# A change to a kernel

A Trainium2 kernel in raw Bass. Each change is traced through the code before it is run; then its result is given, and at the end why.

## The inputs

From the reference program:

~~~python
kernel_name = 'mk_decoder_preln_d4_seqx_r8_fec6e7'
~~~

The reference program's inputs, by name, type and shape:

~~~text
x: float32 [8, 256, 128]
ctx_1024: float32 [8, 512, 128]
mask_SxS2_bf1: bool [256, 512]
mask_BxS2_ik0: int32 [8, 512]
L0_attn_w_qkv: float32 [128, 3072]
L0_attn_w_out: float32 [1024, 128]
L0_attn_b_out: float32 [128]
L0_xattn_Wq: float32 [128, 128]
L0_xattn_bq: float32 [128]
L0_xattn_Wk: float32 [128, 128]
L0_xattn_bk: float32 [128]
L0_xattn_Wv: float32 [128, 128]
L0_xattn_bv: float32 [128]
L0_xattn_Wo: float32 [128, 128]
L0_xattn_bo: float32 [128]
L0_ffn_gate_w: float32 [8, 128]
L0_ffn_w13_weight: float32 [8, 512, 128]
L0_ffn_w2_weight: float32 [8, 128, 256]
L1_attn_Wq: float32 [128, 128]
L1_attn_bq: float32 [128]
L1_attn_Wk: float32 [128, 128]
L1_attn_bk: float32 [128]
L1_attn_Wv: float32 [128, 128]
L1_attn_bv: float32 [128]
L1_xattn_Wq: float32 [128, 128]
L1_xattn_bq: float32 [128]
L1_xattn_Wk: float32 [128, 128]
L1_xattn_bk: float32 [128]
L1_xattn_Wv: float32 [128, 128]
L1_xattn_bv: float32 [128]
L1_ffn_W_r: float32 [128, 128]
L1_ffn_W_k: float32 [128, 128]
L1_ffn_W_v: float32 [128, 128]
L1_ffn_mu_r: float32 [128]
L1_ffn_mu_k: float32 [128]
L2_attn_W_qkv: float32 [128, 384]
L2_attn_b_qkv: float32 [384]
L2_attn_W_proj: float32 [128, 128]
L2_attn_b_proj: float32 [128]
L2_xattn_Wq: float32 [128, 128]
L2_xattn_bq: float32 [128]
L2_xattn_Wk: float32 [128, 128]
L2_xattn_bk: float32 [128]
L2_xattn_Wv: float32 [128, 128]
L2_xattn_bv: float32 [128]
L2_xattn_Wo: float32 [128, 128]
L2_xattn_bo: float32 [128]
L2_ffn_clip_x: float32 [1]
L2_ffn_clip_down: float32 [1]
L2_ffn_w_gate: float32 [352, 128]
L2_ffn_w_up: float32 [352, 128]
L2_ffn_w_down: float32 [128, 352]
L3_attn_W_q: float32 [128, 128]
L3_attn_b_q: float32 [128]
L3_attn_W_k: float32 [128, 128]
L3_attn_b_k: float32 [128]
L3_attn_W_v: float32 [128, 128]
L3_attn_b_v: float32 [128]
L3_attn_W_o: float32 [128, 128]
L3_attn_b_o: float32 [128]
L3_xattn_Wq: float32 [128, 128]
L3_xattn_Wk: float32 [128, 128]
L3_xattn_Wv: float32 [128, 128]
L3_xattn_Wo: float32 [128, 128]
L3_xattn_Wg: float32 [128, 128]
L3_xattn_bg: float32 [128]
L3_ffn_qweights: int32 [6, 128, 128]
L3_ffn_scales: float32 [6, 128, 8]
L3_ffn_biases: float32 [6, 128]
L3_ffn_lora_a: float32 [6, 32, 128]
L3_ffn_lora_b: float32 [6, 128, 32]
L3_ffn_ln_gamma: float32 [3, 128]
L3_ffn_ln_beta: float32 [3, 128]
~~~

## The kernel

This version passes the check below. Parts that the changes do not touch are left out, as marked.

~~~python
from contextlib import ExitStack
import numpy as np
import concourse.bass as bass
from concourse import mybir
F32 = mybir.dt.float32
BF16 = mybir.dt.bfloat16
U8 = mybir.dt.uint8
I32 = mybir.dt.int32
ALU = mybir.AluOpType
ACT = mybir.ActivationFunctionType
X = mybir.AxisListType.X
ENG = mybir.EngineType
P = 128
B, S, SC, D = 8, 256, 512, 128
T = B * S
TC = B * SC
NT = 512
H, DH = 16, 8
PAIRS = H // 2
# ... lines 20 to 24 left out
NEG = -1e30
# ... lines 26 to 39 left out
class Signal:
    def __init__(self, ctx, nc, name):
        self.sem = ctx.enter_context(nc.semaphore(name))
        self.base = 0
    def at(self, n):
        return n + self.base
    def advance(self, n):
        self.base += n
class Signals(dict):
    def __init__(self, ctx, nc):
        self.ctx, self.nc = ctx, nc
# ... lines 51 to 53 left out
    def advance(self, **counts):
        for name, n in counts.items():
            self[name].advance(n)
class Core:
    pass
def setup(nc, ctx, io):
    c = Core()
    c.nc, c.io = nc, io
    def sb(name, shape, dt):
        return ctx.enter_context(nc.sbuf_tensor(name, shape, dt))
    c.xT = sb("xT", [P, T], F32)
    c.xn = sb("xn", [P, T], F32)
    c.mean_w = sb("mean_w", [P, P], F32)
    c.ident = sb("ident", [P, P], F32)
    c.ident_b = sb("ident_b", [P, P], BF16)
    c.consts = sb("consts", [P, CONST_W], F32)
    c.mask_b = sb("mask_b", [P, MASK_W], BF16)
    c.q_stack = [sb(f"q_stack{i}", [P, PAIRS, S], BF16) for i in range(2)]
    c.k_stack = [sb(f"k_stack{i}", [P, PAIRS, SC], BF16) for i in range(2)]
    c.v_pad = [sb(f"v_pad{i}", [P, SC // P, H, VW], F32) for i in range(2)]
    c.kmask_b = sb("kmask_b", [PAIRS, B * S], BF16)
    c.arena = sb("arena", [P, ARENA_W], F32)
# ... lines 76 to 79 left out
    c.sig = Signals(ctx, nc)
# ... lines 81 to 92 left out
NS = len(SHIFTS)
SU = 64
PAD = max(SHIFTS)
MASK_W = 2 * SC + 4 * S + 6 * P + 2 * NS * SU + B * SU
ARENA_W = 26 * 1024
class Carver:
    def __init__(self, c, start=0):
        self.c, self.at = c, start
    def f32(self, *shape):
        n = int(np.prod(shape))
        v = self.c.arena[:, self.at:self.at + n]
        self.at += n
        assert self.at <= ARENA_W, self.at
        return fold(v, shape)
    def bf16(self, *shape):
        n = int(np.prod(shape)) // 2
        v = self.c.arena[:, self.at:self.at + n].bitcast(BF16)
        self.at += n
        assert self.at <= ARENA_W, self.at
        return fold(v, shape)
def head_of(i):
    return 2 * (i // 2) + 1 - i % 2
def fold(v, shape):
    if len(shape) == 1:
        return v
    names = "abcdef"[:len(shape)]
    return v.rearrange(f"p ({' '.join(names)}) -> p {' '.join(names)}", **{n: k for n, k in zip(names, shape)})
def pairs(nc, engine, body):
# ... lines 121 to 163 stand in the diff
def norm_variance(c, pe, square, out):
    for j in range(4):
        mm = c_matmul(pe, out[:, j:j + 1], square[:, j * P:(j + 1) * P], c.mean_w[:, 0:1])
    return mm
def norm_spread(c, pe, rstd, out):
    for j in range(4):
        mm = c_matmul(pe, out[:, j * P:(j + 1) * P], rstd[:, j:j + 1].to_broadcast([P, P]), c.ident[:, :])
# ... lines 171 to 182 stand in the diff
        pe.wait_ge(g["ln_square"].sem, g["ln_square"].at(t + 1))
        norm_variance(c, pe, square[:, t, :], ps[:, 6 + t % 2, 0:4]).then_inc(g["ln_var"].sem, 1)
        if t:
            spread(t - 1)
        if follow and t > 1:
            follow(t - 2)
    spread(3)
    if follow:
        follow(2)
        follow(3)
def norm_act(c, act, centred, square, std, follow=None):
    g, ps = c.sig, c.ps
    def deviation(t):
        act.wait_ge(g["ln_var"].sem, g["ln_var"].at(t + 1))
        act.activation(std[:, 4 * t:4 * t + 4], ps[:, 6 + t % 2, 0:4], ACT.Sqrt,
                       bias=c.consts[:, C_EPS:C_EPS + 1]).then_inc(g["ln_std"].sem, 1)
    act.activation(c.small[:, NT:NT + 1], c.consts[:, C_EPS:C_EPS + 1], ACT.Sqrt)
    for t in range(4):
        act.wait_ge(g["ln_centred"].sem, g["ln_centred"].at(t + 1))
        act.activation(square[:, t, :], centred[:, t, :], ACT.Square).then_inc(g["ln_square"].sem, 1)
        if t:
            deviation(t - 1)
    if follow:
        follow(0)
    deviation(3)
    if follow:
        for t in range(1, 4):
            follow(t)
def norm_dve(c, dve, centred, std, rstd, padded=None):
    g, ps = c.sig, c.ps
    def invert(t):
        dve.wait_ge(g["ln_std"].sem, g["ln_std"].at(t + 1))
        dve.reciprocal(rstd[:, 4 * t:4 * t + 4], std[:, 4 * t:4 * t + 4]).then_inc(g["ln_rstd"].sem, 1)
    def scale(t):
        dve.wait_ge(g["ln_spread"].sem, g["ln_spread"].at(t + 1))
        if padded is None:
            mm = dve.tensor_tensor(c.xn[:, t * NT:(t + 1) * NT], centred[:, t, :], ps[:, t, :], ALU.mult)
        else:
            mm = dve.tensor_tensor(padded[:, 2 * t:2 * t + 2, 1:S + 1],
                                   centred[:, t, :].rearrange("p (b s) -> p b s", b=2),
                                   ps[:, t, :].rearrange("p (b s) -> p b s", b=2), ALU.mult)
        mm.then_inc(g["ln_scaled"].sem, 1)
    for t in range(4):
        dve.wait_ge(g["ln_mean"].sem, g["ln_mean"].at(t + 1))
        dve.tensor_tensor(centred[:, t, :], c.xT[:, t * NT:(t + 1) * NT], ps[:, t, :],
# ... lines 228 to 235 left out
def norm_advance(c):
    c.sig.advance(ln_mean=4, ln_centred=4, ln_square=4, ln_var=4, ln_std=4, ln_rstd=4, ln_spread=4, ln_scaled=4)
def norm_buffers(c, cv):
    return cv.f32(4, NT), cv.f32(4, NT), c.small[:, 0:16], c.small[:, 16:32]
def layer_norm(c, padded=None):
    centred, square, std, rstd = norm_buffers(c, Carver(c))
    with c.nc.Block() as block:
        @block.tensor
        def _(pe):
            norm_pe(c, pe, square, rstd)
        @block.scalar
        def _(act):
            norm_act(c, act, centred, square, std)
        @block.vector
# ... lines 250 to 255 stand in the diff
    NB = XI // P
    kexp = [cv.f32(NB, S) for _ in range(2)]
    w = cv.f32(4 * XI + 1)
    wq, wk = w[:, 0:XI], w[:, XI:2 * XI]
    wv, wo = fold(w[:, 2 * XI:3 * XI], (NB, P)), fold(w[:, 3 * XI:4 * XI], (NB, P))
    bo = w[:, 4 * XI:4 * XI + 1]
# ... lines 262 to 275 left out
    SCALE = XDH ** -0.5
    def heads(v):
        return v.rearrange("p (h d) -> p h d", h=XH)
    def steps(engine, body):
        body(0, 0, True, False)
        body(0, 1, True, True)
        with nc.Fori(1, B // 2, 1, engines=[engine]) as it:
# ... lines 283 to 297 stand in the diff
                    pool.wait_ge(g["q_recip"].sem, g["q_recip"].at(s * 2 + t + 1))
                    pool.tensor_tensor(heads(qtok[par][:, t, :]), heads(qtok[par][:, t, :]),
                                       qrec[t].unsqueeze(2).to_broadcast([P, XH, XDH]), ALU.mult).then_inc(g["q_soft"].sem, 1)
            steps(ENG.Pool, step)
        @block.tensor
        def _(pe):
            pe.wait_ge(g["weights_in"].sem, g["weights_in"].at(16))
            def step(it, par, front, back):
# ... lines 306 to 323 left out
                if back:
                    for u in range(4):
# ... lines 326 to 333 left out
                        for j in range(4):
                            mm = pe.transpose(ps[:, 4 + u % 2, j * P:(j + 1) * P],
                                              kexp[prv][:, 4 * q4 + j, t * P:(t + 1) * P], c.ident[:, :])
# ... lines 337 to 406 left out
        def _(dve):
            def step(it, par, front, back):
# ... lines 409 to 425 left out
                def q_sum(t):
                    dve.wait_ge(g["q_exp"].sem, g["q_exp"].at(s * 2 + t + 1))
                    dve.tensor_reduce(qsum[t], heads(qtok[par][:, t, :]), X, ALU.add).then_inc(g["q_sum"].sem, 1)
# ... lines 429 to 443 left out
                if back:
                    dve.wait_ge(g["k_recip"].sem, g["k_recip"].at(s))
                    for u in range(2):
                        dve.wait_ge(g["context"].sem, g["context"].at(b * 2 + u + 1))
                        cb = ps[:, 4 + u, :].rearrange("p (j d) -> p j d", j=4)
                        for r in (slice(0, 64), slice(64, 128)):
# ... lines 450 to 455 left out
                    q_max(0)
                    q_max(1)
                    q_sum(0)
                    q_sum(1)
                if back:
                    dve.wait_ge(g["out_proj"].sem, g["out_proj"].at(s))
                    xb = c.xT[:, bass.ds(b * S, S)]
# ... lines 463 to 470 stand in the diff
                 ("q_soft", 2), ("k_recip", 1)):
        g[n].advance(k * B)
W_Q, W_K, W_V = 0, P, 2 * P
W_BV, W_BQ, W_BK, W_BO = 3 * P, 4 * P, 4 * P + 1, 4 * P + 2
W_O = 4 * P + 4
W_G = W_O + P
W_BG = W_G + P
A_CTX = 8 * NT
A_SUMMED = 0
A_V = A_SUMMED + GROUPS * T
A_REST = A_V + (TC // P) * P
M_X, M_XT = 0, 2 * SC
M_CAUSAL = M_XT + 4 * S
M_SHIFT = M_CAUSAL + 6 * P
M_EARLIER = M_SHIFT + 2 * NS * SU
def wait_counted(c, eng, sem, value):
    if not isinstance(value, int):
        eng.wait_ge(c.sig["loaded"].sem, 64)
    eng.wait_ge(sem, value)
def load_weights(c, eng, slot, name):
    src = c.io[name]
    eng.dma_start(c.att_w[slot][:, 0:src.shape[1]], src).then_inc(c.sig[f"loaded{slot}"].sem, 16)
STORES = 16 * len(PRODUCTS)
def split_parts(c, nk):
    cv = Carver(c, ARENA_W - 3 * (T + B * nk) // 2)
    return cv.bf16(3, T), cv.bf16(3, B * nk)
def store_parts(c, eng, which, nk, t0, t1, sem):
    qpart, kpart = split_parts(c, nk)
    part, scratch, step = (qpart, c.q_scratch, 2 * S) if which == "q" else (kpart, c.k_scratch, 2 * nk)
    at = slice(t0 * step, t1 * step)
    for r, a, count in PRODUCTS:
# ... lines 502 to 505 left out
        eng.dma_start(scratch[:, r:r + count, at], src).then_inc(sem, 16)
def project(c, slot, nk, from_ctx, key_mask):
    nc, g, ps = c.nc, c.sig, c.ps
    w = c.att_w[slot]
    kv_src = c.arena[:, A_CTX:A_CTX + B * nk] if from_ctx else c.xn[:, :]
    rest = fold(c.arena[:, 0:4 * NT], (4, NT))
    qpart, kpart = split_parts(c, nk)
    vt = fold(c.arena[:, A_V:A_REST], (TC // P, P))
# ... lines 514 to 520 left out
    with nc.Block() as block:
        @block.sync
        def _(sp):
            sp.wait_ge(g["parts"].sem, g["parts"].at(PER))
            store_parts(c, sp, "q", nk, 0, 1, g["stored_first"].sem)
            store_parts(c, sp, "k", nk, 0, 1, g["stored_first"].sem)
            sp.wait_ge(g["stored_first"].sem, g["stored_first"].at(2 * STORES))
            for hf in range(2):
                load_stacks(c, sp, 0, hf, 0, 0, nk, 0 if key_mask else None)
        @block.tensor
        def _(pe):
            pe.wait_ge(g[f"loaded{slot}"].sem, g[f"loaded{slot}"].at(16))
# ... lines 533 to 554 left out
        def _(act):
            act.wait_ge(g[f"loaded{slot}"].sem, g[f"loaded{slot}"].at(16))
# ... lines 557 to 569 left out
        def _(dve):
            dve.wait_ge(g[f"loaded{slot}"].sem, g[f"loaded{slot}"].at(16))
            bv = w[:, W_BV:W_BV + P].unsqueeze(1)
            nv = 0
            for n, (x, part, at, u) in enumerate(units):
# ... lines 575 to 578 left out
                dve.scalar_tensor_tensor(rest[:, n % 4, :], ps[:, n % 4, :], w[:, bias:bias + 1],
                                         part[:, at[0], u * NT:(u + 1) * NT], ALU.add, ALU.subtract).then_inc(g["rest"].sem, 1)
# ... lines 581 to 594 left out
        def _(pool):
            for n, (x, part, at, u) in enumerate(units):
                s = slice(u * NT, (u + 1) * NT)
                pool.wait_ge(g["part1"].sem, g["part1"].at(n + 1))
                pool.tensor_tensor(part[:, at[2], s], rest[:, n % 4, :], part[:, at[1], s], ALU.subtract).then_inc(g["parts"].sem, 1)
    n, nv = len(units), NTI * NKU
    g.advance(qk_proj=n, v_proj=nv, part0=n, rest=n, part1=n, parts=n, v_kept=nv, stored_first=2 * STORES)
# ... lines 602 to 604 left out
def load_stacks(c, sp, par, hf, q_at, k_at, nk, key_mask_at=None):
    sem = c.sig[f"stacked{par}{hf}"].sem
    prs = slice(HALF * hf, HALF * hf + HALF)
    for e in range(2):
        for stack, scratch, at, m in ((c.q_stack, c.q_scratch, q_at, S), (c.k_stack, c.k_scratch, k_at, nk)):
            sp.dma_start(stack[par][64 * e:64 * e + ROW_MASK, prs, 0:m],
                         scratch[:, :, bass.ds(at, m)].rearrange("(q e d) r t -> e (d r) q t", e=2, d=DH)[e, :, prs, :]).then_inc(sem, 16)
        if key_mask_at is not None:
            sp.dma_start(c.k_stack[par][64 * e + ROW_MASK:64 * e + ROW_MASK + 1, prs, 0:nk],
                         c.kmask_b[prs, bass.ds(key_mask_at, S)]).then_inc(sem, 16)
class AttendBuffers:
    def __init__(self, c, wide):
# ... lines 617 to 619 left out
        cv = Carver(c, A_REST)
# ... lines 621 to 679 left out
def attend_pool(c, buf, pool, nch, causal=False):
    g = c.sig
    pool.memset(buf.ones, 1.0).then_inc(g["cleared"].sem, 1)
    pool.wait_ge(g["cleared"].sem, g["cleared"].at(1))
# ... lines 684 to 731 left out
def sum_waits(c, pe, grp, b, first, front, ready="probs"):
# ... lines 733 to 741 left out
def attend_wide(c, masked):
# ... lines 743 to 749 left out
    with nc.Block() as block:
        @block.sync
        def _(sp):
            attend_transfers(c, buf, sp, SC, False)
        @block.gpsimd
        def _(pool):
            attend_pool(c, buf, pool, nch)
# ... lines 757 to 864 left out
        def _(dve):
            def step(s):
                par = s % 2
                for n in range(NSCORE):
# ... lines 869 to 872 left out
                    if masked:
                        dve.tensor_tensor_reduce(buf.junk[t], ps[:, t, :], c.mask_b[:, M_X + t * SC:M_X + (t + 1) * SC], 1.0, FLOOR,
                                                 op0=ALU.add, op1=ALU.max, accum_out=out).then_inc(g["maxed"].sem, 1)
# ... lines 876 to 887 left out
    c.sig.advance(row_max=2 * B, cleared=1, scores=nscore * B, stored_q=STORES, stored_k1=STORES, stored_k2=STORES, stored_k3=STORES, maxed=nscore * B, negmax=2 * B, turned=2 * B, turned_out=2 * B,
                  logits=H * B, probs=H * B, summed=GROUPS * B, summed_out0=2 * B, summed_out1=2 * B, v_padded=B, max_rounded=2 * B,
                  max_placed0=32 * B, max_placed1=32 * B,
                  **{f"stacked{i}{j}": 16 * loads * B // 2 for i in range(2) for j in range(2)})
# ... lines 892 to 901 left out
        def _(sp):
            attend_transfers(c, buf, sp, S, key_mask)
        @block.gpsimd
        def _(pool):
            attend_pool(c, buf, pool, nch, True)
# ... lines 907 to 1049 left out
def shift_attention(c, slot, name):
# ... lines 1051 to 1053 left out
    cv = Carver(c)
# ... lines 1055 to 1062 left out
    centred, square, std, rstd = norm_buffers(c, Carver(c, norm_at))
# ... lines 1064 to 1079 left out
        at = PAD + SU * u - 2 * o
# ... lines 1081 to 1087 left out
    with nc.Block() as block:
        @block.sync
        def _(sp):
            load_weights(c, sp, slot, name)
        @block.gpsimd
        def _(pool):
            pool.memset(kp[:, :, 0:PAD], 0.0).then_inc(g["cleared"].sem, 1)
            pool.memset(vp[:, :, 0:PAD], 0.0).then_inc(g["cleared"].sem, 1)
            pool.memset(pick, 0.0).then_inc(g["cleared"].sem, 1)
            pool.wait_ge(g["cleared"].sem, g["cleared"].at(3))
            for j in range(B // 2):
                r = slice(32 * j, 32 * j + 32)
                pool.tensor_copy(pick[r, 2 * j:2 * j + 2, :],
                                 fold(c.consts[r, C_HEAD:C_HEAD + 2 * P], (2, P))).then_inc(g["picks"].sem, 1)
# ... lines 1102 to 1110 left out
            for u in range(NU):
                if u + 2 < NU:
                    multiply(u + 2)
                for p in added_pairs(u):
                    pv = pairs_out[u % 2][:, p, :, :, :]
                    pool.wait_ge(g["weighted"].sem, g["weighted"].at(weighted[u] + npairs(u) + p + 1))
                    pool.tensor_tensor(pv[:, 0, :, :], pv[:, 0, :, :], pv[:, 1, :, :], ALU.add).then_inc(g["added"].sem, 1)
        @block.tensor
        def _(pe):
            def project(t):
                if t == 0:
                    pe.wait_ge(g[f"loaded{slot}"].sem, g[f"loaded{slot}"].at(16))
# ... lines 1123 to 1201 left out
        def _(act):
            def keep(t):
                if t == 0:
                    act.wait_ge(g[f"loaded{slot}"].sem, g[f"loaded{slot}"].at(16))
# ... lines 1206 to 1218 left out
        def _(dve):
# ... lines 1220 to 1238 left out
            def divide(u):
# ... lines 1240 to 1243 left out
                dve.tensor_reduce(tot, e.rearrange("p o m -> p m o"), X, ALU.add).then_inc(g["summed"].sem, 1)
# ... lines 1245 to 1262 left out
            def residual(u):
                dve.wait_ge(g["out_proj"].sem, g["out_proj"].at(u + 1))
                x = fold(c.xT[:, :], (B, S))[:, :, SU * u:SU * (u + 1)]
                dve.scalar_tensor_tensor(x, ps[:, OB, :].rearrange("p (b n) -> p b n", b=B), w[:, BIAS + 3:BIAS + 4], x,
                                         ALU.add, ALU.add).then_inc(g["residual"].sem, 1)
            dve.wait_ge(g["cleared"].sem, g["cleared"].at(3))
# ... lines 1269 to 1288 left out
    g.advance(cleared=3, picks=4, qkv_kept=12, qkv_proj=12, scores=NU, pool_products=pool_products[-1],
              dve_products=dve_products[-1], weighted=weighted[NU], added=added[NU], less_max=NU, normed=NU, own_weighted=NU,
              own_spread=NU, spread=2 * NU, residual=NU, out_proj=NU, probs=NU, max_raw=NU, summed=NU, recip=NU)
    g[f"loaded{slot}"].advance(16)
def combine(c, slot, guard=False, gated=False):
# ... lines 1294 to 1296 left out
    cv = Carver(c, A_REST)
# ... lines 1298 to 1302 left out
    with nc.Block() as block:
# ... lines 1304 to 1345 left out
        def _(act):
            for t in TS:
                act.wait_ge(g["num"].sem, g["num"].at(t + 1))
                act.activation(num[:, t, :], ps[:, 1 + t % 2, :], ACT.Identity).then_inc(g["num_kept"].sem, 1)
            if gated:
                for t in TS:
                    act.wait_ge(g["gate_in"].sem, g["gate_in"].at(t + 1))
                    act.activation(gate[:, t, :], ps[:, 1 + t % 2, :], ACT.Sigmoid, bias=w[:, W_BG:W_BG + 1])\
                       .then_inc(g["gate_out"].sem, 1)
        @block.vector
        def _(dve):
            def add(t):
# ... lines 1358 to 1376 left out
        def _(pool):
            if gated:
                for t in TS:
                    pool.wait_ge(g["quotient"].sem, g["quotient"].at(t + 1))
                    pool.wait_ge(g["gate_out"].sem, g["gate_out"].at(t + 1))
                    pool.tensor_tensor(out[:, t, :], out[:, t, :], gate[:, t, :], ALU.mult).then_inc(g["divided"].sem, 1)
    g.advance(den=1, den_recip=1, num=NTI, num_kept=NTI, den_spread=NTI, quotient=NTI, out_proj=NTI, residual=NTI)
    if gated:
        g.advance(gate_in=NTI, gate_out=NTI, divided=NTI)
    if guard:
        g.advance(den_fixed=1)
TURN_COLS = 5 + 2 * B
class TurnedWeights:
    def __init__(self, c):
        cv = Carver(c, ARENA_W - 2 * B * P)
        self.turned = cv.f32(2, B, P)
        cv = Carver(c, ARENA_W - 2 * B * P - 4 * B * P - 5 * P)
        self.table = cv.f32(2, B, P)
        self.other = cv.f32(2, B, P)
        self.raw = cv.f32(5, P)
        self.cols = c.small[:, 704:704 + TURN_COLS]
        self.bias = [c.small[:, 736 + B * i:736 + B * i + B] for i in range(4)]
def fetch_turned(c, sp):
    g, tw = c.sig, TurnedWeights(c)
    sp.dma_start(tw.raw.rearrange("p a n -> p (a n)"), c.io["w_l1a"]).then_inc(g["turn_in"].sem, 16)
    sp.dma_start(tw.table.rearrange("p a i n -> p (a i n)"), c.io["rope"]).then_inc(g["turn_in"].sem, 16)
# ... lines 1403 to 1418 left out
def batch_attention(c):
    nc, g, ps = c.nc, c.sig, c.ps
    tw = TurnedWeights(c)
    cv = Carver(c)
# ... lines 1423 to 1430 left out
    centred, square, std, rstd = norm_buffers(c, Carver(c, norm_at))
# ... lines 1432 to 1438 left out
        at = slice(SU * u, SU * (u + 1))
# ... lines 1440 to 1442 left out
    with nc.Block() as block:
        @block.gpsimd
        def _(pool):
            pool.memset(kp[:, 0, :], 0.0).then_inc(g["cleared"].sem, 1)
            pool.memset(vp[:, 0, :], 0.0).then_inc(g["cleared"].sem, 1)
            pool.wait_ge(g["cleared"].sem, g["cleared"].at(2))
# ... lines 1449 to 1456 left out
            for u in range(NU):
                if u + 2 < NU:
                    multiply(u + 2)
                for p in range(ADDED):
                    pv = pairs_out[u % 2][p]
                    pool.wait_ge(g["weighted"].sem, g["weighted"].at((2 * u + 1) * NP + p + 1))
                    pool.tensor_tensor(pv[:, 0, :, :], pv[:, 0, :, :], pv[:, 1, :, :], ALU.add).then_inc(g["added"].sem, 1)
# ... lines 1464 to 1559 left out
        def _(dve):
# ... lines 1561 to 1574 left out
            def divide(u):
                e = soft[u % 2]
                dve.wait_ge(g["probs"].sem, g["probs"].at(u + 1))
                dve.tensor_reduce(total, e.rearrange("p o m -> p m o"), X, ALU.add).then_inc(g["summed"].sem, 1)
                dve.wait_ge(g["summed"].sem, g["summed"].at(2 * u + 1))
                dve.tensor_scalar(total, total, 1.0, None, ALU.add).then_inc(g["summed"].sem, 1)
# ... lines 1581 to 1598 left out
            dve.wait_ge(g["cleared"].sem, g["cleared"].at(2))
# ... lines 1600 to 1618 left out
    g.advance(turn_in=48, turn_made=12, cleared=2, qkv_kept=20, qkv_proj=12, scores=NU,
              pool_products=NU * (NP - 1), dve_products=NU, weighted=2 * NU * NP, added=ADDED * NU, less_max=NU, normed=NU,
              spread=2 * NU, residual=NU, out_proj=NU, probs=NU, max_raw=NU, summed=2 * NU, recip=NU)
def wide_head_attention(c, slot):
    nc, g, ps = c.nc, c.sig, c.ps
    w = c.att_w[slot]
    cv = Carver(c)
# ... lines 1626 to 1643 left out
    with nc.Block() as block:
        @block.sync
        def _(sp):
            def body(it):
                for par in range(2):
                    b = it * 2 + par
                    at = b * SC if isinstance(it, int) else sp.snap(b * SC)
                    if not isinstance(it, int):
                        wait_counted(c, sp, g["v_proj"].sem, g["v_proj"].at(b - 1))
                    sp.dma_start(csrc[par][:, :], c.io["ctxT"][:, bass.ds(at, SC)]).then_inc(g[f"src_in{par}"].sem, 16)
            pairs(nc, ENG.SP, body)
        @block.gpsimd
        def _(pool):
            def body(it):
                for par in range(2):
                    b = it * 2 + par
                    if not isinstance(it, int):
                        pool.wait_ge(g["v_proj"].sem, g["v_proj"].at(b - 1))
                    pool.tensor_copy(qsrc[par][:, :], c.xn[:, bass.ds(b * S, S)]).then_inc(g["staged"].sem, 1)
            pairs(nc, ENG.Pool, body)
        @block.tensor
        def _(pe):
            pe.wait_ge(g[f"loaded{slot}"].sem, g[f"loaded{slot}"].at(16))
# ... lines 1667 to 1741 left out
        def _(dve):
            def step(it, par, front, back):
# ... lines 1744 to 1756 left out
                if back:
                    dve.wait_ge(g["summed"].sem, g["summed"].at(s))
                    xb = c.xT[:, bass.ds(b * S, S)]
                    dve.tensor_tensor(xb, ps[:, 7, 0:S], xb, ALU.add).then_inc(g["residual"].sem, 1)
# ... lines 1761 to 1768 left out
    g.advance(staged=B, q_proj=B, k_proj=B, v_proj=B, q_kept=B, k_kept=B, v_kept=B, normed=2 * B, turned=2 * B,
              turned_out=2 * B, probs=2 * B, scores=2 * B, residual=B, summed=B, max_raw=2 * B, maxed=2 * B, recip=2 * B,
              src_in0=16 * B // 2, src_in1=16 * B // 2)
# ... lines 1772 to 1788 left out
def experts(c):
    nc, g, ps = c.nc, c.sig, c.ps
    cv = Carver(c)
# ... lines 1792 to 1811 left out
    with nc.Block() as block:
        @block.sync
        def _(sp):
            sp.dma_start(w[:, 0:NE], c.io["w_moe"][:, 0:NE]).then_inc(g["weights_in"].sem, 16)
            sp.dma_start(esel, c.io["esel"]).then_inc(g["weights_in"].sem, 16)
            sp.dma_start(w[:, NE:], c.io["w_moe"][:, NE:]).then_inc(g["experts_in"].sem, 16)
            fetch_turned(c, sp)
    layer_norm(c)
    with nc.Block() as block:
        @block.gpsimd
        def _(pool):
            pool.wait_ge(g["weights_in"].sem, g["weights_in"].at(32))
            pool.tensor_copy(esel_b, esel)
            turn_weights(c, pool)
            pool.wait_ge(g["experts_in"].sem, g["experts_in"].at(16))
        @block.tensor
        def _(pe):
            pe.wait_ge(g["weights_in"].sem, g["weights_in"].at(32))
            for t in range(TT):
                mm = pe.matmul(ps[:, 0, t * NE:(t + 1) * NE], c.xn[:, t * P:(t + 1) * P], w_gate, start=True, stop=True)
            mm.then_inc(g["scores"].sem, 1)
            pe.wait_ge(g["shares"].sem, g["shares"].at(1))
            for t in range(TT):
                mm = pe.transpose(ps[0:3 * NE, 1 + t // 8, :].bitcast(BF16)[:, t % 8 * P:(t % 8 + 1) * P],
                                  share_parts[:, t, :], c.ident_b[:, :])
            mm.then_inc(g["turned"].sem, 1)
        @block.scalar
        def _(act):
            act.wait_ge(g["maxed"].sem, g["maxed"].at(1))
            act.activation(e, lg, ACT.Exp).then_inc(g["probs"].sem, 1)
        @block.vector
        def _(dve):
            made = [0]
            def link(mm):
                made[0] += 1
                mm.then_inc(g["route_chain"].sem, 1)
                dve.wait_ge(g["route_chain"].sem, g["route_chain"].at(made[0]))
# ... lines 1849 to 1881 left out
    g.advance(weights_in=32, experts_in=16, scores=1, shares=1, turned=1, maxed=1, probs=1, route_chain=route_links[0])
    with nc.Block() as block:
# ... lines 1884 to 1930 left out
        def _(dve):
            def body(t):
# ... lines 1933 to 1942 left out
                dve.tensor_tensor(xt, ps[:, 7, :], xt, ALU.add).then_inc(g["residual"].sem, 1)
            tiles(nc, ENG.DVE, body)
        @block.gpsimd
        def _(pool):
            def body(t):
                first = isinstance(t, int)
                for n in range(U):
                    pool.wait_ge(g["gated"].sem, g["gated"].at(t * U + n + 1))
                    pool.wait_ge(g["share_out"].sem, g["share_out"].at(t * NE + n // 2 + 1))
                    pool.tensor_tensor(acts[n % 4][:, :], gated[n % 2][:, :], share_e[n // 2 % 2][:, :], ALU.mult)\
                        .then_inc(g["act_made"].sem, 1)
            tiles(nc, ENG.Pool, body)
    g.advance(share_in=NE * NTI, share_out=NE * NTI, gate=U * NTI, up=U * NTI, silu=U * NTI, gated=U * NTI,
              act_made=U * NTI, down=NTI, residual=NTI)
def token_shift_ffn(c):
    nc, g, ps = c.nc, c.sig, c.ps
    cv = Carver(c, 2 * 4 * NT)
# ... lines 1960 to 1965 left out
    with nc.Block() as block:
        @block.sync
        def _(sp):
            sp.dma_start(w, c.io["w_shift"]).then_inc(g["weights_in"].sem, 16)
        @block.gpsimd
        def _(pool):
            pool.memset(xpad[:, :, 0:1], 0.0).then_inc(g["cleared"].sem, 1)
    layer_norm(c, padded=xpad)
    with nc.Block() as block:
        @block.gpsimd
        def _(pool):
            for t in TS:
                cur, prev = xpad[:, 2 * t:2 * t + 2, 1:S + 1], xpad[:, 2 * t:2 * t + 2, 0:S]
                pool.tensor_tensor(two(step[:, t, :]), cur, prev, ALU.subtract).then_inc(g["shift_step"].sem, 1)
            for t in TS:
                pool.wait_ge(g["k_relu"].sem, g["k_relu"].at(t + 1))
                pool.tensor_tensor(k2[:, t, :], k[:, t, :], k[:, t, :], ALU.mult).then_inc(g["k_square"].sem, 1)
        @block.vector
        def _(dve):
            dve.wait_ge(g["weights_in"].sem, g["weights_in"].at(16))
# ... lines 1986 to 2000 left out
        def _(pe):
            pe.wait_ge(g["weights_in"].sem, g["weights_in"].at(16))
            for t in TS:
                pe.wait_ge(g["mixed"].sem, g["mixed"].at(t + 1))
                pe.matmul(ps[:, t, :], w[:, P:2 * P], xk[:, t, :], start=True, stop=True).then_inc(g["k_proj"].sem, 1)
                pe.matmul(ps[:, 4 + t, :], w[:, 0:P], xr[:, t, :], start=True, stop=True).then_inc(g["q_proj"].sem, 1)
            for t in TS:
                pe.wait_ge(g["k_square"].sem, g["k_square"].at(t + 1))
                pe.matmul(ps[:, t, :], w[:, 2 * P:3 * P], k2[:, t, :], start=True, stop=True).then_inc(g["down"].sem, 1)
        @block.scalar
        def _(act):
            for t in TS:
                act.wait_ge(g["k_proj"].sem, g["k_proj"].at(t + 1))
                act.activation(k[:, t, :], ps[:, t, :], ACT.Relu).then_inc(g["k_relu"].sem, 1)
                act.wait_ge(g["q_proj"].sem, g["q_proj"].at(t + 1))
                act.activation(r[:, t, :], ps[:, 4 + t, :], ACT.Sigmoid).then_inc(g["r_out"].sem, 1)
    g.advance(weights_in=16, cleared=1, shift_step=NTI, k_relu=NTI, k_square=NTI, mixed=NTI, down=NTI, r_out=NTI,
              gated=NTI, k_proj=NTI, q_proj=NTI)
def quantised_ffn(c):
    nc, g, ps = c.nc, c.sig, c.ps
    cv = Carver(c)
# ... lines 2022 to 2033 left out
    sig = sm[:, 24:26]
# ... lines 2035 to 2052 left out
    def spread_max(pe, which, ready, n):
        pe.wait_ge(ready.sem, ready.at(n))
        pe.transpose(ps[0:1, 7, 0:P], amax[:, which:which + 1], c.ident[:, :]).then_inc(g["max_turned"].sem, 1)
# ... lines 2056 to 2058 left out
    with nc.Block() as block:
        @block.sync
        def _(sp):
            sp.dma_start(w, c.io["w_quant"]).then_inc(g["weights_in"].sem, 16)
            sp.dma_start(clip, c.io["clips"]).then_inc(g["weights_in"].sem, 16)
    layer_norm(c)
    with nc.Block() as block:
        @block.scalar
        def _(act):
            act.wait_ge(g["weights_in"].sem, g["weights_in"].at(32))
            act.activation(sig, clip, ACT.Sigmoid).then_inc(g["clip_sig"].sem, 1)
        @block.vector
        def _(dve):
# ... lines 2072 to 2074 left out
            dve.wait_ge(g["weights_in"].sem, g["weights_in"].at(32))
# ... lines 2076 to 2101 left out
        def _(pe):
            spread_max(pe, 0, g["x_max"], 1)
            pe.wait_ge(g["w_quant"].sem, g["w_quant"].at(1))
            for i in range(3):
                for a in range(NB):
                    mm = pe.transpose(ps[:, i, :].bitcast(BF16)[:, a * P:(a + 1) * P], wq[:, i, a * P:(a + 1) * P],
                                      c.ident_b[:, :])
                mm.then_inc(g["turned"].sem, 1)
    g.advance(quant_chain=chain_n[0], weights_in=32, clip_sig=1, x_max=1, w_quant=1, x_quant=NTI, turned=3)
# ... lines 2111 to 2114 left out
        def _(pe):
            def body(t):
                first = isinstance(t, int)
                x = xq[:, bass.ds(t * NT, NT)]
                for n in range(U):
                    if not first:
                        pe.wait_ge(g["gated"].sem, g["gated"].at((t - 1) * U + n + 1))
                    pe.matmul(ps[:, n, :], wT[:, 0, n * P:(n + 1) * P], x, start=True, stop=True).then_inc(g["gate"].sem, 1)
                    pe.matmul(ps[:, U + n, :], wT[:, 1, n * P:(n + 1) * P], x, start=True, stop=True).then_inc(g["up"].sem, 1)
            tiles(nc, ENG.PE, body)
        @block.scalar
        def _(act):
            def body(t):
                for n in range(U):
                    act.wait_ge(g["gate"].sem, g["gate"].at(t * U + n + 1))
                    act.activation(h[:, n, bass.ds(t * NT, NT)], ps[:, n, :], ACT.Silu, scale=up_scale[:, n:n + 1])\
                       .then_inc(g["silu"].sem, 1)
            tiles(nc, ENG.Activation, body)
# ... lines 2133 to 2145 left out
    g.advance(gate=U * NTI, up=U * NTI, silu=U * NTI, gated=U * NTI, h_max=U * NTI)
    with nc.Block() as block:
        @block.vector
        def _(dve):
            link = linker(dve)
            dve.tensor_reduce(amax[:, 1:2], hmax, X, ALU.max).then_inc(g["x_max"].sem, 1)
            tensor_scale(dve, link, 1)
            dve.tensor_scalar(down_scale, wscale[:, 6:7], scale[:, 1:2], None, ALU.mult).then_inc(g["h_scale"].sem, 1)
        @block.tensor
        def _(pe):
            spread_max(pe, 1, g["x_max"], 1)
    g.advance(quant_chain=chain_n[0], x_max=1, h_scale=1, max_turned=2, max_top=2, max_spread=2)
    magic = c.consts[:, C_MAGIC:C_MAGIC + 1].to_broadcast([P, NT])
    with nc.Block() as block:
        @block.scalar
        def _(act):
            def body(t):
                for n in range(U):
                    hb = h[:, n, bass.ds(t * NT, NT)]
                    act.activation(hb, hb, ACT.Identity, scale=rec[:, 1:2], bias=c.consts[:, C_MAGIC:C_MAGIC + 1])\
                       .then_inc(g["h_rounded"].sem, 1)
            tiles(nc, ENG.Activation, body)
        @block.vector
        def _(dve):
            def body(t):
                for n in range(U):
                    hb = h[:, n, bass.ds(t * NT, NT)]
                    dve.wait_ge(g["h_rounded"].sem, g["h_rounded"].at(t * U + n + 1))
                    dve.tensor_scalar(hb, hb, MAGIC - 128.0, MAGIC + 127.0, ALU.max, ALU.min).then_inc(g["h_clipped"].sem, 1)
                dve.wait_ge(g["down"].sem, g["down"].at(t + 1))
                xt = c.xT[:, bass.ds(t * NT, NT)]
                dve.scalar_tensor_tensor(xt, ps[:, 0, :], down_scale, xt, ALU.mult, ALU.add).then_inc(g["residual"].sem, 1)
            tiles(nc, ENG.DVE, body)
        @block.gpsimd
        def _(pool):
            def body(t):
                for n in range(U):
                    pool.wait_ge(g["h_clipped"].sem, g["h_clipped"].at(t * U + n + 1))
                    pool.tensor_tensor(hq[:, n, bass.ds(t * NT, NT)], h[:, n, bass.ds(t * NT, NT)], magic, ALU.subtract).then_inc(g["h_quant"].sem, 1)
            tiles(nc, ENG.Pool, body)
# ... lines 2186 to 2196 left out
    g.advance(h_rounded=U * NTI, h_clipped=U * NTI, h_quant=U * NTI, down=NTI, residual=NTI)
def lora_ffn(c):
    nc, g, ps = c.nc, c.sig, c.ps
    cv = Carver(c)
# ... lines 2201 to 2208 left out
    std, rstd = c.small[:, 0:16], c.small[:, 16:32]
    TS = range(NTI)
    with nc.Block() as block:
        @block.sync
        def _(sp):
            sp.dma_start(qw.bitcast(I32), c.io["qweights"]).then_inc(g["weights_in"].sem, 16)
            sp.dma_start(qs, c.io["qscales"]).then_inc(g["weights_in"].sem, 16)
            sp.dma_start(lab[0:LR, :, :], c.io["lora"]).then_inc(g["weights_in"].sem, 16)
            sp.dma_start(cols, c.io["lora_cols"]).then_inc(g["weights_in"].sem, 16)
    layer_norm(c)
    with nc.Block() as block:
        @block.vector
        def _(dve):
            dve.wait_ge(g["weights_in"].sem, g["weights_in"].at(64))
            dve.tensor_scalar(y[:, 0:2, :].rearrange("p a n -> p (a n)")[:, 0:NL * P], qw.bitcast(I32), 1.0 / 7.5, -1.0,
                              ALU.mult, ALU.add).then_inc(g["made"].sem, 1)
            dve.wait_ge(g["made"].sem, g["made"].at(1))
            yy = y[:, 0:2, :].rearrange("p a n -> p (a n)")[:, 0:NL * P].rearrange("p (a n) -> p a n", n=LG)
            dve.tensor_tensor(yy, yy, qs.unsqueeze(2).to_broadcast([P, NL * P // LG, LG]), ALU.mult).then_inc(g["made"].sem, 1)
# ... lines 2228 to 2231 left out
        def _(pe):
            pe.wait_ge(g["weights_in"].sem, g["weights_in"].at(64))
            pe.wait_ge(g["made"].sem, g["made"].at(2))
# ... lines 2235 to 2241 left out
    g.advance(weights_in=64, made=2, turned=2)
    with nc.Block() as block:
        @block.tensor
        def _(pe):
            def spread(n, t):
                pe.wait_ge(g["ln_rstd"].sem, g["ln_rstd"].at(n + t + 1))
                norm_spread(c, pe, rstd[:, 4 * t:4 * t + 4], ps[:, 4 + t, :]).then_inc(g["ln_spread"].sem, 1)
            for blk in range(3):
# ... lines 2250 to 2255 left out
                for t in TS:
                    pe.wait_ge(g["y_kept"].sem, g["y_kept"].at(n + t + 1))
                    pe.matmul(ps[:, 4 + t, :], c.mean_w[:, :], y[:, t, :], start=True, stop=True).then_inc(g["ln_mean"].sem, 1)
# ... lines 2259 to 2268 left out
        def _(act):
            def deviation(n, t):
                act.wait_ge(g["ln_var"].sem, g["ln_var"].at(n + t + 1))
                act.activation(std[:, 4 * t:4 * t + 4], ps[:, t, 0:4], ACT.Sqrt,
                               bias=c.consts[:, C_EPS:C_EPS + 1]).then_inc(g["ln_std"].sem, 1)
# ... lines 2274 to 2290 left out
        def _(dve):
            def invert(n, t):
                dve.wait_ge(g["ln_std"].sem, g["ln_std"].at(n + t + 1))
                dve.reciprocal(rstd[:, 4 * t:4 * t + 4], std[:, 4 * t:4 * t + 4]).then_inc(g["ln_rstd"].sem, 1)
            for blk in range(3):
# ... lines 2296 to 2307 left out
                for t in TS:
                    dve.wait_ge(g["down"].sem, g["down"].at(n + t + 1))
                    xt = c.xn[:, t * NT:(t + 1) * NT]
                    dve.scalar_tensor_tensor(xt, ps[:, t, :], cols[:, 2 * blk + 1:2 * blk + 2], xt, ALU.add, ALU.add) \
                      .then_inc(g["residual"].sem, 1)
                    if blk == 2:
                        dve.wait_ge(g["residual"].sem, g["residual"].at(n + t + 1))
                        xt = c.xT[:, t * NT:(t + 1) * NT]
                        dve.tensor_tensor(xt, xt, c.xn[:, t * NT:(t + 1) * NT], ALU.add).then_inc(g["x_final"].sem, 1)
        @block.sync
        def _(sp):
            for t in TS:
                sp.wait_ge(g["x_final"].sem, g["x_final"].at(t + 1))
                sp.dma_start(c.io["out"][:, t * NT:(t + 1) * NT], c.xT[:, t * NT:(t + 1) * NT]).then_inc(g["stored"].sem, 16)
            sp.wait_ge(g["stored"].sem, g["stored"].at(16 * NTI))
def fetch(c, slot, name, ctx_keys=0):
    with c.nc.Block() as block:
        @block.sync
        def _(sp):
            load_weights(c, sp, slot, name)
            if ctx_keys:
                n = 2 * ctx_keys
                src = c.io["ctxT"].rearrange("p (b s) -> p b s", b=B)
                for t in range(B // 2):
                    sp.dma_start(fold(c.arena[:, A_CTX + t * n:A_CTX + (t + 1) * n], (2, ctx_keys)),
                                 src[:, 2 * t:2 * t + 2, 0:ctx_keys]).then_inc(c.sig[f"ctx_in{t}"].sem, 16)
def narrow_attention(c, slot, name, ctx_keys=0, mask=None, key_mask=False, **how):
    fetch(c, slot, name, ctx_keys)
    layer_norm(c)
    project(c, slot, ctx_keys or S, bool(ctx_keys), key_mask)
    if ctx_keys == SC:
        attend_wide(c, mask is not None)
    else:
        attend_short(c, key_mask)
    combine(c, slot, **how)
# ... lines 2343 to 2349 stand in the diff
        batch_attention(c)
        fetch(c, 0, "w_l1x")
        layer_norm(c)
        wide_head_attention(c, 0)
        token_shift_ffn(c)
        shift_attention(c, 1, "w_l2a")
        narrow_attention(c, 0, "w_l2x", ctx_keys=SC)
# ... lines 2357 to 2362 left out
def head_order():
    return np.array([head_of(i) * DH + d for i in range(H) for d in range(DH)])
# ... lines 2365 to 2370 left out
        cols.append((np.eye(P, dtype=np.float32) if wo is None else wo)[heads])
# ... lines 2372 to 2382 left out
def swapped(v):
    return v.reshape(*v.shape[:-1], H, 2, DH // 2)[..., ::-1, :].reshape(v.shape)
# ... lines 2385 to 2387 left out
def rope_tables():
    ar = np.arange(0, DH, 2, dtype=np.float32)
    theta = np.float32(1.0) / (np.power(np.float32(10000.0), ar) / np.float32(DH))
# ... lines 2391 to 2412 left out
def kernel(**a):
# ... lines 2414 to 2419 left out
    masks = [mask[0:P], mask[P:S]] + [t(mask)[i * P:(i + 1) * P] for i in range(SC // P)]
# ... lines 2421 to 2473 left out
    io, placed = {}, {}
    for name, v in arrays.items():
        v = placed[f"in_{name}"] = np.ascontiguousarray(v)
        io[name] = nc.dram_tensor(f"in_{name}", v.shape, mybir.dt.from_np(v.dtype), kind="ExternalInput").ap()
    io["out"] = nc.dram_tensor("out", (P, T), F32, kind="ExternalOutput").ap()
# ... lines 2479 to 2481 left out
~~~

## The check

Each version is built for the chip and then run in the instruction-level simulator with its race detector on. The run must end, and the outputs must be finite and agree with the reference within bounds. A version can fail by a data race, a semaphore race, a deadlock, NaN or inf, wrong values, a read of memory that it has not written, or a refusal by the build. The simulator fills memory that was never written with NaN and refuses most reads of bytes that still belong to an earlier tile. The race detector takes semaphore waits and drains, with what follows from them, as order. Queue order serves between TensorE's matmuls and transposes, except in the row-tile case below; on another engine it does not order a compute instruction's write after an earlier compute instruction's read, whatever the distance. It also counts as data races, when nothing orders them, two engines on one PSUM bank and 32-partition quadrant, reads included; two matmuls from different row tiles of one tiling mode into one bank and quadrant; and two Pool instructions in which different Q7 cores both read or both write the same 16 partitions, the cores being counted from each operand's start partition. A wait on an engine's compute instruction covers its earlier compute instructions. Most reads of SBUF or PSUM bytes last written under another tensor's name are refused, padding included.

## Change 1, to the kernel above

~~~diff
--- before.py
+++ after.py
@@ -121,43 +121,6 @@
     body(0)
     with nc.Fori(1, B // 2, 1, engines=[engine]) as it:
         body(it)
-def preload(c):
-    nc, g = c.nc, c.sig
-    kmask = c.arena[0:PAIRS, 0:B * S].bitcast(I32)
-    mask_u8 = c.arena[:, B * S:B * S + MASK_W // 4].bitcast(U8)
-    with nc.Block() as block:
-        @block.sync
-        def _(sp):
-            sp.dma_start(c.xT[:, :], c.io["xT"]).then_inc(g["loaded"].sem, 16)
-            sp.dma_start(c.consts[:, :], c.io["consts"]).then_inc(g["loaded"].sem, 16)
-            sp.dma_start(mask_u8, c.io["masks"]).then_inc(g["loaded"].sem, 16)
-            sp.dma_start(kmask, c.io["kmask"]).then_inc(g["loaded"].sem, 16)
-        @block.vector
-        def _(dve):
-            dve.memset(c.mean_w[:, :], 1.0 / D).then_inc(g["made"].sem, 1)
-            for i in range(2):
-                dve.memset(c.q_stack[i][:, :, :], 1.0).then_inc(g["made"].sem, 1)
-                dve.memset(c.k_stack[i][:, :, :], 1.0).then_inc(g["made"].sem, 1)
-            dve.wait_ge(g["loaded"].sem, g["loaded"].at(64))
-            dve.tensor_scalar(c.mask_b[:, :], mask_u8, -1.0, -NEG, ALU.add, ALU.mult).then_inc(g["made"].sem, 1)
-            dve.tensor_copy(c.ident[:, :], c.consts[:, 1:1 + P]).then_inc(g["made"].sem, 1)
-            dve.tensor_copy(c.ident_b[:, :], c.consts[:, 1:1 + P]).then_inc(g["made"].sem, 1)
-            dve.tensor_scalar(c.kmask_b[:, :], kmask, 0.0, NEG, ALU.is_equal, ALU.mult).then_inc(g["made"].sem, 1)
-            dve.wait_ge(g["made"].sem, g["made"].at(5))
-            for i in range(2):
-                dve.tensor_scalar(c.k_stack[i][:, :, :], c.k_stack[i][:, :, :], c.consts[:, 0:1], None,
-                                  ALU.mult).then_inc(g["made"].sem, 1)
-        @block.gpsimd
-        def _(pool):
-            for i in range(2):
-                pool.memset(c.v_pad[i][:, :, :, :], 0.0).then_inc(g["cleared"].sem, 1)
-            pool.wait_ge(g["cleared"].sem, g["cleared"].at(2))
-            for i in range(2):
-                pool.memset(c.v_pad[i][:, :, :, DH:DH + 1], 1.0).then_inc(g["cleared"].sem, 1)
-            pool.wait_ge(g["cleared"].sem, g["cleared"].at(4))
-    g["loaded"].advance(64)
-    g["made"].advance(11)
-    g["cleared"].advance(4)
 def keep_clock(c, pe, n, bank=7, width=NT):
     for _ in range(n):
         pe.matmul(c.ps[:, bank, 0:width], c.ident_b[:, :], c.mask_b[:, 0:width], start=True, stop=True, skip_group_check=True)
@@ -171,12 +134,14 @@
     return mm
 def c_matmul(pe, out, lhsT, rhs):
     return pe.matmul(out, lhsT, rhs, start=True, stop=True, skip_group_check=True)
-def norm_pe(c, pe, square, rstd, follow=None):
+def norm_pe(c, pe, square, rstd, follow=None, arrive=None):
     g, ps = c.sig, c.ps
     def spread(t):
         pe.wait_ge(g["ln_rstd"].sem, g["ln_rstd"].at(t + 1))
         norm_spread(c, pe, rstd[:, 4 * t:4 * t + 4], ps[:, t, :]).then_inc(g["ln_spread"].sem, 1)
     for t in range(4):
+        if arrive:
+            arrive(t)
         pe.matmul(ps[:, t, :], c.mean_w[:, :], c.xT[:, t * NT:(t + 1) * NT],
                   start=True, stop=True).then_inc(g["ln_mean"].sem, 1)
     for t in range(4):
@@ -250,6 +215,66 @@
         def _(dve):
             norm_dve(c, dve, centred, std, rstd, padded)
     norm_advance(c)
+class FirstLoads:
+    def __init__(self, c):
+        cv = Carver(c, ARENA_W - B * S - MASK_W // 4)
+        self.kmask = cv.f32(B * S)[0:PAIRS, :].bitcast(I32)
+        self.masks = cv.f32(MASK_W // 4).bitcast(U8)
+def begin(c, w_lin):
+    nc, g = c.nc, c.sig
+    first = FirstLoads(c)
+    centred, square, std, rstd = norm_buffers(c, Carver(c))
+    with nc.Block() as block:
+        @block.sync
+        def _(sp):
+            for t in range(4):
+                at = slice(t * NT, (t + 1) * NT)
+                sp.dma_start(c.xT[:, at], c.io["xT"][:, at]).then_inc(g[f"x_in{t}"].sem, 16)
+                if t == 1:
+                    sp.dma_start(c.consts[:, :], c.io["consts"]).then_inc(g["consts_in"].sem, 16)
+            sp.dma_start(w_lin, c.io["w_lin"]).then_inc(g["weights_in"].sem, 16)
+            sp.dma_start(first.masks, c.io["masks"]).then_inc(g["loaded"].sem, 16)
+            sp.dma_start(first.kmask, c.io["kmask"]).then_inc(g["loaded"].sem, 16)
+        @block.tensor
+        def _(pe):
+            def arrive(t):
+                if t == 0:
+                    pe.wait_ge(g["mean_made"].sem, g["mean_made"].at(1))
+                pe.wait_ge(g[f"x_in{t}"].sem, g[f"x_in{t}"].at(16))
+            norm_pe(c, pe, square, rstd, arrive=arrive)
+        @block.scalar
+        def _(act):
+            act.wait_ge(g["consts_in"].sem, g["consts_in"].at(16))
+            norm_act(c, act, centred, square, std)
+        @block.vector
+        def _(dve):
+            dve.memset(c.mean_w[:, :], 1.0 / D).then_inc(g["mean_made"].sem, 1)
+            dve.wait_ge(g["consts_in"].sem, g["consts_in"].at(16))
+            dve.tensor_copy(c.ident[:, :], c.consts[:, 1:1 + P])
+            dve.tensor_copy(c.ident_b[:, :], c.consts[:, 1:1 + P])
+            norm_dve(c, dve, centred, std, rstd)
+        @block.gpsimd
+        def _(pool):
+            for i in range(2):
+                pool.memset(c.v_pad[i][:, :, :, :], 0.0).then_inc(g["cleared"].sem, 1)
+            for i in range(2):
+                pool.memset(c.q_stack[i][:, :, :], 1.0).then_inc(g["made"].sem, 1)
+            pool.wait_ge(g["cleared"].sem, g["cleared"].at(2))
+            for i in range(2):
+                pool.memset(c.v_pad[i][:, :, :, DH:DH + 1], 1.0).then_inc(g["made"].sem, 1)
+    norm_advance(c)
+    g.advance(x_in0=16, x_in1=16, x_in2=16, x_in3=16, consts_in=16, mean_made=1, cleared=2, made=4)
+def make_masks(c, pool):
+    g, first = c.sig, FirstLoads(c)
+    for i in range(2):
+        pool.memset(c.k_stack[i][:, :, :], 1.0).then_inc(g["made"].sem, 1)
+    pool.wait_ge(g["loaded"].sem, g["loaded"].at(32))
+    pool.tensor_scalar(c.mask_b[:, :], first.masks, -1.0, -NEG, ALU.add, ALU.mult).then_inc(g["made"].sem, 1)
+    pool.tensor_scalar(c.kmask_b[:, :], first.kmask, 0.0, NEG, ALU.is_equal, ALU.mult).then_inc(g["made"].sem, 1)
+    pool.wait_ge(g["made"].sem, g["made"].at(4))
+    for i in range(2):
+        pool.tensor_scalar(c.k_stack[i][:, :, :], c.k_stack[i][:, :, :], c.consts[:, 0:1], None,
+                           ALU.mult).then_inc(g["made"].sem, 1)
 def linear_attention(c):
     nc, g, ps = c.nc, c.sig, c.ps
     cv = Carver(c)
@@ -283,15 +308,13 @@
             body(it, 0, True, True)
             body(it, 1, True, True)
         body(B // 2, 0, False, True)
-    with nc.Block() as block:
-        @block.sync
-        def _(sp):
-            sp.dma_start(w, c.io["w_lin"]).then_inc(g["weights_in"].sem, 16)
-    layer_norm(c)
+    assert cv.at <= ARENA_W - B * S - MASK_W // 4
+    begin(c, w)
     with nc.Block() as block:
         @block.gpsimd
         def _(pool):
             pool.memset(cbd[:, :, :], 0.0).then_inc(g["cleared"].sem, 1)
+            make_masks(c, pool)
             def step(it, par, front, back):
                 s = it * 2 + par
                 for t in range(2 if front else 0):
@@ -463,8 +486,7 @@
                     dve.scalar_tensor_tensor(xb, ps[:, 7, 0:S], bo, xb, ALU.add, ALU.add).then_inc(g["residual"].sem, 1)
             dve.wait_ge(g["cleared"].sem, g["cleared"].at(1))
             steps(ENG.DVE, step)
-    g["weights_in"].advance(16)
-    g["cleared"].advance(1)
+    g.advance(weights_in=16, cleared=1, loaded=32, made=6)
     for n, k in (("staged", 1), ("k_proj", 4), ("q_proj", 2), ("k_turned", 4), ("context", 2), ("through", 2), ("fold", 1),
                  ("out_proj", 1), ("k_exp", 4), ("q_exp", 2), ("k_max", 4), ("q_max", 2), ("q_less_max", 2), ("q_sum", 2),
                  ("q_recip", 2), ("k_kept", 4), ("context_kept", 2), ("through_kept", 2), ("folded", 1), ("residual", 1),
@@ -2343,7 +2365,6 @@
 def decoder(nc, io):
     with ExitStack() as ctx:
         c = setup(nc, ctx, io)
-        preload(c)
         linear_attention(c)
         narrow_attention(c, 0, "w_l0x", ctx_keys=SC, mask="given")
         experts(c)
~~~

### Trace

1. Hunks in the diff's order.
   - `preload` is removed. It made 64 increments on `loaded`, 11 on `made` and 4 on `cleared`, and wrote `xT`, `consts`, `mean_w`, `ident`, `ident_b`, `mask_b`, `kmask_b`, the stacks and `v_pad`.
   - `norm_pe` gains `arrive`, called before each mean matmul (banks 0 to 3).
   - `FirstLoads`, `begin` and `make_masks` are new. They touch the arena's tail and the signals `x_in0..3`, `consts_in`, `mean_made`, `weights_in`, `loaded`, `cleared` and `made`.
   - `linear_attention` calls `begin(c, w)` in place of its load block and `layer_norm`, asserts on `cv.at`, and runs `make_masks` on Pool.
   - Its closing advance becomes `weights_in=16, cleared=1, loaded=32, made=6`.
   - `decoder` drops `preload(c)`.

2. Does PE read `mean_w` or `xT` too early? At t=0 PE waits for `mean_made` 1, then `x_in0` 16. At t=1 it waits for `x_in1` 16, and at t=3 for `x_in3` 16. Each semaphore has exactly one DMA, so 16 means that whole transfer has landed. DVE reads `c.xT` for tile t after `ln_mean` t+1, which PE raises after its own wait. The ordering carries through.

3. Who writes `ident` before `norm_spread` reads it? DVE issues `dve.tensor_copy(c.ident[:, :], ...)` without an increment. PE enters `spread(t)` only after `ln_rstd` t+1, raised by a later DVE reciprocal, and a wait on an engine's compute instruction covers its earlier compute instructions. DVE reads `consts` after `consts_in` 16. ACT waits for `consts_in` before its first `Sqrt` on `C_EPS`. Both readers of `consts` are covered.

4. Arena space. `norm_buffers(c, Carver(c))` takes words 0 to 4095. The w_lin DMA writes `w`, now in the same block as the norm. Previously `w` was loaded in a block before `layer_norm` with the same buffers and had to survive it, so `w` lies outside them. `FirstLoads` starts at ARENA_W - 2048 - MASK_W/4 and fills exactly the tail: 2048 words for `kmask`, then MASK_W/4 words holding MASK_W bytes. `assert cv.at <= ARENA_W - B * S - MASK_W // 4` keeps the linear buffers below it. The DMA writes and the Pool reads use the same arena tensor.

5. Pool in `begin`. The two full `v_pad` memsets take `cleared` to 2. The `q_stack` memsets take `made` to 2. `wait_ge(cleared, 2)` precedes the `DH:DH+1` memsets, which take `made` to 4. The advances `cleared=2, made=4` match. The overwrite is ordered by the wait.

6. Pool in `make_masks`, with `made` base 4. The `k_stack` memsets give 5 and 6. The wait `loaded.at(32)` is 32, and the two DMAs give 16+16. `mask_b` gives 7 and `kmask_b` gives 8. The wait `made.at(4)` is 8. The two in-place multiplies give 9 and 10. The advance of 6 brings the base to 10. All operands are in SBUF and start at partition 0, so the core-to-partition mapping is the same throughout. The pointer scalar is [P,1] of `consts`, landed in the earlier block. This Pool work cannot block by itself.

7. `cleared` in linear attention: its base is 2, the `cbd` memset brings 3, and DVE waits for `cleared.at(1)` = 3. This is consistent. `weights_in` receives 16 in `begin`, PE waits for `at(16)` from base 0, and the advance follows.

8. Could something read `mask_b` while Pool is writing it? `keep_clock` reads `c.mask_b[:, 0:width]`. Its callers are not printed, and lines 306 to 406 of the linear PE stream are mostly left out. The printed parts show no such call, so this stays open without a finding.

9. Removed increments: which waits depended on `loaded` reaching 64? The relative wait in `preload` went with it. Another wait remains in `wait_counted`:
   `if not isinstance(value, int): eng.wait_ge(c.sig["loaded"].sem, 64)`.
   It bypasses `at`, so 64 is an absolute semaphore value. The old four DMAs (xT, consts, masks, kmask) gave 4*16 = 64, so it passed at once. Now xT goes to `x_in0..3`, consts to `consts_in`, and only masks and kmask increment `loaded`, to 32. `load_weights` uses `loaded{slot}`, that is `loaded0` and `loaded1`, which are other semaphores. The hunks add no further increment, and `advance` changes only the Python base.

10. Is that branch reached? `wide_head_attention` runs `pairs(nc, ENG.SP, body)`. First trip: it=0 is an int, so par 0 and 1 issue the DMAs for b=0 and b=1 without the counted wait. Then `nc.Fori(1, B // 2, 1, ...)` gives runtime it = 1, 2, 3. At it=1, par=0, b = it*2 is an expression and `not isinstance(it, int)` holds, so `wait_counted(c, sp, g["v_proj"].sem, g["v_proj"].at(b - 1))` runs. `at` returns the expression plus the base, which is not an int. SP therefore waits for `loaded` >= 64 while it holds 32.

11. Consequence. SP never issues the `csrc[0]` load for b=2, so `src_in0` stays at 16 of the 64 that its advance expects. The projections of later batches have no source, PE and the engines after it stop, and the block cannot end. A middle trip (it=2) and the last (it=3) are never entered. `decoder` calls `wide_head_attention(c, 0)` unconditionally after `batch_attention`. Other calls of `wait_counted` may sit in left-out lines and would stall earlier in the same way.

12. Remaining places. The `made` waits in `lora_ffn` use `at`, so the new base of 10 is harmless. Six semaphore names are added, and the full number cannot be formed from the printed lines.

13. Weighing. The startup overlap is carefully ordered: x tiles, identities and masks all have closing waits. The finding that holds on every schedule is the absolute wait for 64 on a semaphore that now ends at 32. A possible race on `mask_b` rests on unseen lines and ranks below it. The forecast is a hang, with SP stopped in its runtime loop, at the latest in the wide-head attention.

Verdict before the run: it deadlocks (chance of passing: 3 in 100).

### Result

The version deadlocked.

~~~text
DeadlockException: Deadlock detected!
simulate(): machine quiescent with 7 timeline(s) still parked — deadlock:
  The program has branches, so an instruction said to be still to come may never run.
  Core 0: SP is stuck at I-16687 (FusedRegOps, just before kernel.py:1675): loaded (Sem106) is 32 and must be >= 64. Everything found on this core that adds to it has run; SP I-59 (DMACopy, kernel.py:237) is the last in program order.
  Core 0: PL is stuck at I-16691 (FusedRegOps, just before kernel.py:1684): v_proj (Sem150) is 10 and must be >= 11. PE I-6337 (Matmult, kernel.py:1708) would add 1, but comes 8 instructions after I-6325, where PE is stuck; 17 more instructions would add to it.
  Core 0: ACT is stuck at I-6503 (Activation, kernel.py:1745): q_proj (Sem123) is 18 and must be >= 19. PE I-6326 (Matmult, kernel.py:1699) would add 1, but comes 1 instruction after I-6325, where PE is stuck; 5 more instructions would add to it.
  Core 0: PE is stuck at I-6325 (EventSemaphore, just before kernel.py:1699): src_in0 (Sem207) is 16 and must be >= 32. SP I-6214 (DMACopy, kernel.py:1675) would add 16, but comes 2 instructions after I-16687, where SP is stuck.
  Core 0: DVE is stuck at I-6621 (TensorTensor, kernel.py:1770): v_proj (Sem150) is 10 and must be >= 11. PE I-6337 (Matmult, kernel.py:1708) would add 1, but comes 8 instructions after I-6325, where PE is stuck; 17 more instructions would add to it.
~~~

## Trying a fix

Steps 9 to 11 found this fault. SP at I-16687, before line 1675, needs `loaded` >= 64 but has 32; PE then sees `src_in0` at 16 of 32. The repair must match the absolute count in `wait_counted` to the two remaining `loaded` DMAs.

~~~diff
--- before.py
+++ after.py
@@ -508,5 +508,5 @@
 def wait_counted(c, eng, sem, value):
     if not isinstance(value, int):
-        eng.wait_ge(c.sig["loaded"].sem, 64)
+        eng.wait_ge(c.sig["loaded"].sem, 32)
     eng.wait_ge(sem, value)
 def load_weights(c, eng, slot, name):
~~~

The masks and kmask DMAs raise `loaded` to exactly 32, and Pool waits for both in `make_masks`, so the patched wait is met before any later block. The true wait on `v_proj` stays. No buffer or increment changes. The remaining risk is a fault after the first runtime trip of the wide-head loads, or a race that the deadlock hid; the printed lines show neither. Chance of passing: 90 in 100.

The patched version passed the check.

The run confirms that a total of 32 meets the wait, and that no second fault lay behind the hang in the check; the patched version was not run on a chip. The patch cures the fault: SP still waits for `loaded` and then for `v_proj`, and the startup overlap stays whole. It gives up nothing, but the literal must be recounted whenever a DMA on `loaded` moves. The printed code shows no other place to mend.

## Why change 1 failed

A wait for a literal value can end only if the increments that the whole program makes on its semaphore reach that value; `advance` changes the Python base and `at` alone, not the semaphore. The rule comes from the code's own count and the message. Before the change, `preload` protected the line with its two further DMAs. Why the extra wait exists is not printed.

On a chip (not run) the semaphore would also stop short. The Trainium skill's page "Debugging Trainium Hangs" lists unsatisfiable semaphore waits as a cause of kernel hangs.

The trace in hindsight. Steps 9 to 11 decided it, and their account of SP holds. Step 11's sentence that the trips it=2 and it=3 are never entered is true of SP but not of Pool. Pool waits for `v_proj` at the base plus b - 1. The message has `v_proj` at 10, which fits a base of 8 and two finished batches, and Pool needs 11. That points to b=4, the first batch of Pool's own trip it=2.

Step 4 inferred the place of `w` partly from left-out lines. Step 8 left the callers of `keep_clock` open, and step 12 the total of semaphores. The patched version keeps every hunk of this change, so those doubts bring no failure in the check; for the chip that settles nothing. Step 11's possible earlier stall through another `wait_counted` call did not occur: SP stopped at the `csrc` load. The `mask_b` race was a doubt, not a fault, and the run of the patched version shows none.

To carry over. When a change moves DMAs off a semaphore or deletes the block that incremented it, search the whole kernel for waits on that semaphore with literal thresholds, which base bookkeeping through `at` does not adjust, and recount the total they can reach.
